# A change to a kernel

A Trainium2 kernel in raw Bass. Each change is traced through the code before it is run; then its result is given, and at the end why.

## The inputs

From the reference program:

~~~python
kernel_name = 'mk_prb_d1_jaxref_r8_8e6943'
~~~

The reference program's inputs, by name, type and shape:

~~~text
L0_attn_x: float32 [2, 1024, 128]
L0_attn_wq: float32 [1024, 128]
L0_attn_w_kv_down: float32 [64, 128]
L0_attn_w_k_up: float32 [1024, 64]
L0_attn_w_v_up: float32 [1024, 64]
L0_attn_wo: float32 [128, 1024]
L0_ffn_gate_weight: float32 [16, 128]
L0_ffn_expert_up: float32 [16, 128, 64]
L0_ffn_expert_down: float32 [16, 64, 128]
L0_ffn_shared_up: float32 [128, 256]
L0_ffn_shared_down: float32 [256, 128]
~~~

## The kernel

This version passes the check below. Parts that the changes do not touch are left out, as marked.

~~~python
from contextlib import ExitStack
import numpy as np
import concourse.bass as bass
from concourse import mybir
f32 = mybir.dt.float32
f32r = mybir.dt.float32r
bf16 = mybir.dt.bfloat16
ALU = mybir.AluOpType
ACT = mybir.ActivationFunctionType
AX = mybir.AxisListType
P = 128
B, S, D = 2, 1024, 128
HEADS, HD, LAT = 16, 64, 64
TILES = B * S // P
QB = S // P
QUADS = HEADS // 4
UNITS = B * QUADS
HALF = HD // 2
E, EI, SI = 16, 64, 256
CH = (E * EI + SI) // P
ECH = E * EI // P
GROUPS, TOPG, TOPK = 4, 2, 4
SCALING = 2.5
EPS = 1e-5
TB = 512
LONG, SHORT = [7, 6, 5, 4], [0, 1, 2, 3]
RING = 8
LAG = 3
SLOTS = LAG + 1
PAIRS = 2
GRPS = 4 * PAIRS * UNITS
FAST = 7
SLOW = QB + 1 - FAST
def unit_of(k):
    return k // 8
def pair_of(k):
    return k % 8 // 4
def blocks_of(k, r):
    return (LONG if r < 2 else SHORT)[k % 4] + 1
def ring_col(k, r):
    return k % RING * 4 + r
QW = S // 4
PIECES = 8
EARLY = [6, 5]
LATER = sum(EARLY)
def early_pieces(w, k):
    return [sum(EARLY[:w]) + k] if k < EARLY[w] else []
def pieces_at(k):
    return [k + LATER] if 0 <= k < PIECES * UNITS - LATER else []
def quarter(e):
    return slice(e % 4 * QW, e % 4 * QW + QW)
def rope_bank(e):
    return 6 + e % 2 if e < LATER else 7
PAD = E // 2
BLOCKS = B * S // TB
PASSES, PASS_CH, DOWN_LAG = B * S // (2 * TB), 2 * ECH, 2
STACK = 16
SWAPS = 4 * 16
RING4 = 4
def block_kernel(nc, x, wq, w_token, w_kup, w_vup, wo, e_up, e_down, s_up, s_down,
                 c_rope, c_ident, c_mask, c_sel, c_lower, out):
    ctx = ExitStack()
    with ctx:
        def sb(name, shape, dt, into=ctx):
            return into.enter_context(nc.sbuf_tensor(name, shape, dt))
        def sem(name):
            return ctx.enter_context(nc.semaphore(name))
        acc = sb("acc", [P, TILES, P], f32)
        rope = sb("rope", [P, 2, S], f32)
        xT = sb("xT", [P, B * S], f32)
        lT = sb("lT", [P, B * S], f32r)
        wqT = sb("wqT", [P, 2 * QUADS, P], f32)
        wkT = sb("wkT", [P, 2 * QUADS, 2, P], f32r)
        lat = sb("lat", [P, TILES, LAT], f32)
        latp = sb("latp", [P, TILES, LAT], f32)
        mix = sb("mix", [P, HEADS // 2, P], f32)
        ident = sb("ident", [P, P], f32)
        identb = sb("identb", [P, P], bf16)
        mask = sb("mask", [P, S], bf16)
        prod = sb("prod", [P, 2, 2, 2, QW], f32)
# ... lines 81 to 85 left out
        first = ExitStack()
        with first:
            xn = sb("xn", [P, TILES, P], f32, first)
            wq_raw = sb("wq_raw", [P, 2 * QUADS, P], f32, first)
        roped = [roped0, sb("roped1", [P, 2, 2, S], f32)]
        early = ExitStack()
        with early:
# ... lines 93 to 96 left out
            wk_raw = sb("wk_raw", [P, 2 * QUADS, P], f32, early)
            wv_raw = sb("wv_raw", [P, HEADS // 2, LAT], f32, early)
            woT = sb("woT", [P, HEADS // 2, P], f32, early)
            comb3 = sb("comb3", [P, TILES, P], bf16, early)
            sel_raw = sb("sel_raw", [P, ECH * P], f32, early)
            lower = sb("lower", [P, E, E], f32, early)
            mask_raw = sb("mask_raw", [P, P], f32, early)
            token2 = sb("token2", [P, 2 * LAT + E], f32, early)
# ... lines 105 to 109 left out
            up = sb("up", [P, CH * P], f32, early)
            down = sb("down", [P, CH, P], f32, early)
            sel = sb("sel", [P, ECH, P], bf16, early)
            cT = sb("cT", [P, B * S], bf16, early)
        prob = [[sb(f"prob{s}{a}", [P, (QB + 1) * P], f32) for a in range(2)] for s in range(2)]
        zig = [sb(f"zig{s}", [P, 4, 2, FAST, 32], f32) for s in range(RING4)]
        fastT = [sb(f"fastT{s}", [P, 4, 2, FAST, 32], f32) for s in range(RING4)]
        slowT = [sb(f"slowT{s}", [P, 2, SLOW, P], f32) for s in range(SLOTS)]
        oT = [sb(f"oT{s}", [P, 2 * P], f32) for s in range(2)]
        scaled = [sb(f"scaled{s}", [P, 2, 2, P], f32) for s in range(2)]
        ps = ctx.enter_context(nc.psum_tensor("ps", [P, 8, TB], f32))
        def long_ps(a):
            return ps[:, 2 * a:2 * a + 2, :].rearrange("p a n -> p (a n)")
        def row_ps(k, r):
            width = blocks_of(k, r) * P
            return long_ps(r)[:, 0:width] if r < 2 else ps[:, r - 2, 0:width]
        def row_sb(k, r):
            lo = 0 if r < 2 else blocks_of(k, 0) * P
            return prob[k % 2][r % 2][:, lo:lo + blocks_of(k, r) * P]
        def packed_blocks(k):
            return [(r, kb) for r in (0, 2) for kb in range(blocks_of(k, r))]
        in_ident, in_consts, in_token, in_wq, in_wk, in_wv, in_rope, in_exp = map(
            sem, "in_ident in_consts in_token in_wq in_wk in_wv in_rope in_exp".split())
        in_x = [sem("in_x0"), sem("in_x1")]
        zeroed, ln_var, ln_std, ln_done, dve_own = map(sem, "zeroed ln_var ln_std ln_done dve_own".split())
        consts_cast, first_pe, first_act, first_dve = map(
            sem, "consts_cast first_pe first_act first_dve".split())
        comb_done, combT_pe, combT_done = map(sem, "comb_done combT_pe combT_done".split())
        up_pe, silu_act, gated, down_pe, added, shared_up, shared_act, shared_down, shared_out_done = map(
            sem, "up_pe silu_act gated down_pe added shared_up shared_act shared_down shared_out_done".split())
        long_done, short_done, max_done, exp_done, rden_done = map(
            sem, "long_done short_done max_done exp_done rden_done".split())
        slow_pe, slow_act, zig_done, pv_done, o_done, proj_pe, scaled_done, ad_done = map(
            sem, "slow_pe slow_act zig_done pv_done o_done proj_pe scaled_done ad_done".split())
        rope_pe, rope_dve, rot_done, stored = map(sem, "rope_pe rope_dve rot_done stored".split())
        in_fast = [sem(f"in_fast{s}") for s in range(RING4)]
        in_latp = sem("in_latp")
        in_first = [sem("in_first0"), sem("in_first1")]
# ... lines 148 to 150 left out
        def _(sp):
            sp.dma_start(acc[:, 0:QB, :], x[:, 0:QB, :]).then_inc(in_x[0], 16)
            sp.dma_start(ident[:], c_ident).then_inc(in_ident, 16)
            sp.dma_start(woT[:].rearrange("p c n -> p (c n)"), wo).then_inc(in_wv, 16)
            sp.dma_start(wv_raw[:].rearrange("p c l -> p (c l)"), w_vup).then_inc(in_wv, 16)
            sp.dma_start(lower[:], c_lower).then_inc(in_consts, 16)
            sp.dma_start(mask_raw[:], c_mask).then_inc(in_consts, 16)
            sp.dma_start(sel_raw[:], c_sel).then_inc(in_consts, 16)
            sp.dma_start(rope[:], c_rope).then_inc(in_rope, 16)
            def stack(n, p):
                for q in range(2):
                    sp.dma_start(qk[p][:, q, :], roped[n % 2][bass.ds(p, HD, step=2), q]).then_inc(in_first[p], 16)
            def exchange(k):
                s = k % RING4
                sp.wait_ge(zig_done, 2 * k + 2)
                if k >= RING4:
                    sp.wait_ge(pv_done, k - RING4 + 1)
                for qi in range(4):
                    sp.dma_start(fastT[s][:, qi], zig[s][32 * qi:32 * qi + 32]).then_inc(in_fast[s], 16)
            sp.wait_ge(first_act, 9)
            for c in range(4):
                sp.dma_start(latp[bass.ds(c, 32, step=4)], lat[32 * c:32 * c + 32]).then_inc(in_latp, 16)
            sp.wait_ge(rot_done, PIECES)
            for p in range(PAIRS):
                stack(0, p)
            out_tiles = out.rearrange("b (i p) d -> p (b i) d", p=P)
            def stack_half(n, p, q):
                sp.dma_start(qk[p][:, q, :], roped[n % 2][bass.ds(p, HD, step=2), q]).then_inc(in_qk[p], 16)
            for k in range(GRPS):
                exchange(k)
# ... lines 181 to 207 left out
        def _(pe):
            def done(ins):
                ins.then_inc(first_pe, 1)
            def keep_busy(count):
                for _ in range(count):
                    nc.tensor.matmul(ps[:, 6, 0:P], ident[:], ident[:], start=True, stop=True)
# ... lines 214 to 219 left out
            def latents(c):
                bank = (7, 0, 1, 2)[c]
                pe.wait_ge(first_act, c + 4)
                done(nc.tensor.matmul(ps[:, bank, :], token2[:, 0:P], xT[:, c * TB:(c + 1) * TB],
                                      start=True, stop=True))
# ... lines 225 to 248 left out
            def rotary(e):
                n, z = e // PIECES, e % PIECES
                tokens = bass.ds(n // QUADS * S + z % 4 * QW, QW)
                for t in range(2):
                    to = ps[:, rope_bank(e), t * QW:(t + 1) * QW]
                    w = 2 * (n % QUADS) + t
                    if z < 4:
                        last = nc.tensor.matmul(to, wqT[:, w, :], xT[:, tokens], start=True, stop=True)
                    else:
                        nc.tensor.matmul(to, wkT[:, w, 0, :], lT[:, tokens], start=True, stop=False)
                        last = nc.tensor.matmul(to, wkT[:, w, 1, :], lT[:, tokens], start=False, stop=True)
                last.then_inc(rope_pe, 1)
            pe.wait_ge(in_exp, 64)
            for b in range(BLOCKS + 1):
                for c in range(CH - ECH):
# ... lines 264 to 281 left out
                if b <= 2:
                    pe.wait_ge(first_act, 13 + b)
                else:
                    pe.wait_ge(shared_out_done, b - 2)
                for i in range(TB // P):
                    for c in range(CH - ECH):
                        last = nc.tensor.matmul(ps[:, 3 + (b - 1) % 2, i * P:(i + 1) * P],
                                                hid_shared[:, (b - 1) % 2, c, i * P:(i + 1) * P],
                                                down[:, ECH + c, :], start=(c == 0), stop=(c == CH - ECH - 1))
                last.then_inc(shared_down, 1)
            pe.wait_ge(first_dve, 6)
            pe.wait_ge(combT_done, 1)
            pe.wait_ge(shared_out_done, BLOCKS)
            def scores(k, r, chunk):
                p, width = pair_of(k), blocks_of(k, r) * P
                rows = slice(width - P, width)
                lo, hi = chunk * TB, min(chunk * TB + TB, width)
                ended = hi == width
                for a in range(2):
                    half = slice(HD * a, HD * a + HD)
                    to = long_ps(a)[:, lo:hi] if r == 0 else ps[:, a, lo:hi]
                    mm = nc.tensor.matmul(to, qk[p][half, 0, rows], qk[p][half, 1, lo:hi], start=True, stop=True)
                    if ended:
                        mm.then_inc(long_done if r == 0 else short_done, 1)
            def long_scores(k):
                if k:
                    pe.wait_ge(max_done, 4 * k)
                if k % 4 == 0:
                    n, p = unit_of(k), pair_of(k)
                    if n:
                        pe.wait_ge(in_qk[p], 2 * STACK * n)
                    else:
                        pe.wait_ge(in_first[p], 2 * STACK)
                for chunk in range(2):
                    scores(k, 0, chunk)
            def short_scores(k):
                pe.wait_ge(max_done, 4 * k + 1)
                scores(k, 2, 0)
            def turn_slow(k):
                pe.wait_ge(exp_done, 4 * k + 4)
                if k:
                    pe.wait_ge(slow_act, k)
                else:
                    pe.wait_ge(added, 2 * BLOCKS)
                for a in range(2):
                    for n in range(SLOW):
                        at = FAST + n
                        last = nc.tensor.transpose(ps[:, 4, (SLOW * a + n) * P:(SLOW * a + n + 1) * P],
                                                   prob[k % 2][a][:, at * P:(at + 1) * P], ident[:])
                last.then_inc(slow_pe, 1)
            def products(k):
                s, first = k % RING4, QB * (unit_of(k) // QUADS)
                pe.wait_ge(slow_act, k + 1)
                pe.wait_ge(in_fast[s], SWAPS * (k // RING4 + 1))
                if k == 0:
                    pe.wait_ge(in_latp, 64)
                if k:
                    pe.wait_ge(o_done, k)
                for at, (r, kb) in enumerate(packed_blocks(k)):
                    for a in range(2):
                        to = ps[HD * a:HD * a + HD, 6, (r // 2) * P:(r // 2 + 1) * P]
                        if at < FAST:
                            values, probs = latp, fastT[s][:, :, a, at, :]
                        else:
                            values, probs = lat, slowT[k % SLOTS][:, a, at - FAST, :]
                        last = nc.tensor.matmul(to, values[:, first + kb, :], probs, start=(at == 0),
                                                stop=(at == QB))
                last.then_inc(pv_done, 1)
            def project(k):
                m0 = unit_of(k) % QUADS * 2 + pair_of(k)
                pe.wait_ge(o_done, k + 1)
                pe.wait_ge(rope_dve, min(k + LAG + 1 + LATER, PIECES * UNITS))
                if k:
                    pe.wait_ge(scaled_done, 4 * k)
                for c in range(2):
                    for a in range(2):
                        half = slice(HD * a, HD * a + HD)
                        last = nc.tensor.matmul(ps[:, 7 - 2 * a, c * P:(c + 1) * P],
                                                oT[k % 2][half, c * P:(c + 1) * P], mix[half, m0, :],
                                                start=True, stop=True)
                        if c == 1:
                            last.then_inc(proj_pe, 1)
            for w in range(PASSES):
                for k in range(PASS_CH + DOWN_LAG):
# ... lines 366 to 384 left out
                    if d >= 0:
# ... lines 386 to 389 left out
                        for i in range(TB // P):
                            last = nc.tensor.matmul(ps[:, 4 + d // ECH, i * P:(i + 1) * P],
                                                    hid[:, c, i * P:(i + 1) * P], down[:, c, :],
                                                    start=(c == 0 and i == 0), stop=(c == ECH - 1 and i == TB // P - 1))
                        last.then_inc(down_pe, 1)
            for k in range(-1, GRPS + LAG + 1):
                if 0 <= k and k + 1 < GRPS:
                    long_scores(k + 1)
                if k >= LAG + 1:
                    project(k - LAG - 1)
                if 0 <= k < GRPS:
                    turn_slow(k)
                if k + 1 < GRPS:
                    short_scores(k + 1)
                for e in pieces_at(k):
                    if k >= LAG + 1:
                        pe.wait_ge(scaled_done, 4 * (k - LAG - 1) + 2)
                    pe.wait_ge(rope_dve, e)
                    rotary(e)
                if LAG <= k < GRPS + LAG:
                    products(k - LAG)
        @block.scalar
        def _(act):
            def copy(dst, src, scale=1.0):
                return nc.scalar.activation(dst, src, ACT.Copy, scale=scale)
            def copied(ins):
                ins.then_inc(first_act, 1)
            def bank4(bank):
                return ps[:, bank, :].rearrange("p (c n) -> p c n", c=4)
            act.dma_start(acc[:, QB:, :], x[:, QB:, :]).then_inc(in_x[1], 16)
            act.dma_start(token2[:], w_token).then_inc(in_token, 16)
            for half in range(2):
                act.dma_start(wk_raw[LAT * half:LAT * half + LAT].rearrange("p c m -> p (c m)"),
                              w_kup).then_inc(in_wk, 16)
            act.dma_start(wq_raw[:].rearrange("p c m -> p (c m)"), wq).then_inc(in_wq, 16)
            act.dma_start(up[:, E * EI:], s_up).then_inc(in_exp, 16)
            act.dma_start(down[:, ECH:, :], s_down.rearrange("(c p) h -> p c h", p=P)).then_inc(in_exp, 16)
            act.dma_start(up[:, 0:E * EI].rearrange("p (e i) -> p e i", i=EI),
                          e_up.rearrange("e h i -> h e i")).then_inc(in_exp, 16)
            act.dma_start(down[:, 0:ECH, :], e_down.rearrange("(c f) i h -> (f i) c h", f=2)).then_inc(in_exp, 16)
            act.wait_ge(ln_var, 1)
            nc.scalar.activation(std[:, 1, :], std[:, 0, :], ACT.Sqrt).then_inc(ln_std, 1)
            act.wait_ge(in_wk, 32)
            for half in range(2):
                copied(copy(wkT[:, 4 * half:4 * half + 4, 0, :], wk_raw[:, 4 * half:4 * half + 4, :]))
            act.wait_ge(in_wq, 16)
            copied(copy(wqT[:], wq_raw[:], HD ** -0.5))
            for b, bank in enumerate((7, 0, 1, 2)):
                act.wait_ge(first_pe, max(2 * b, 1))
                copied(copy(xT[:, b * TB:(b + 1) * TB], ps[:, bank, :]))
            by_token = ps[:, 3:7, 0:4 * (LAT + E)].rearrange("p b (i n) -> p b i n", i=4)
# ... lines 441 to 450 left out
            for b in range(BLOCKS + 1):
                for c in range(CH - ECH):
                    if b == BLOCKS:
                        break
                    act.wait_ge(shared_up, 2 * b + c + 1)
                    if b >= 2:
                        act.wait_ge(shared_down, b - 1)
                    nc.scalar.activation(hid_shared[:, b % 2, c, :], ps[:, 5 + c, :], ACT.Silu).then_inc(shared_act, 1)
                if b == BLOCKS:
                    act.wait_ge(combT_pe, 1)
                    for half in range(2):
                        last = copy(cT[:, half * S:(half + 1) * S], ps[:, 5 + half, :].bitcast(bf16))
                    last.then_inc(combT_done, 1)
                if b:
                    act.wait_ge(shared_down, b)
                    copy(shared_out[:, 4 * b - 4:4 * b, :], bank4(3 + (b - 1) % 2)).then_inc(shared_out_done, 1)
            for w in range(PASSES):
                for k in range(PASS_CH):
# ... lines 469 to 472 left out
            def copy_output(k):
                act.wait_ge(pv_done, k + 1)
                if k >= 2:
                    act.wait_ge(proj_pe, 2 * (k - 1))
                copy(oT[k % 2][:], ps[:, 6, 0:2 * P]).then_inc(o_done, 1)
            def scale_rows(k):
                act.wait_ge(rden_done, k + 1)
                if k >= 2:
                    act.wait_ge(ad_done, 2 * (k - 1))
                for a in range(2):
                    act.wait_ge(proj_pe, 2 * k + a + 1)
                    for c in range(2):
                        col = ring_col(k, 2 * c + a)
                        copy(scaled[k % 2][:, a, 1 - c, :], ps[:, 7 - 2 * a, c * P:(c + 1) * P],
                             rden[:, col:col + 1]).then_inc(scaled_done, 1)
            def softmax_exp(k, r):
                col = ring_col(k, r)
                act.wait_ge(max_done, 4 * k + r + 1)
                row = row_sb(k, r)
                nc.scalar.activation(row, row, ACT.Exp, bias=negmax[:, col:col + 1], scale=-1.0,
                                     accum_out=den[:, col:col + 1]).then_inc(exp_done, 1)
            def copy_slow(k):
                act.wait_ge(slow_pe, k + 1)
                if k >= SLOTS:
                    act.wait_ge(pv_done, k - SLOTS + 1)
                copy(slowT[k % SLOTS][:], ps[:, 4, :].rearrange("p (a c n) -> p a c n", a=2, c=SLOW)).then_inc(slow_act, 1)
            for k in range(-1, GRPS + LAG + 1):
                if k >= LAG + 1:
                    scale_rows(k - LAG - 1)
                if k + 1 < GRPS:
                    softmax_exp(k + 1, 0)
                    softmax_exp(k + 1, 1)
                if 0 <= k < GRPS:
                    copy_slow(k)
                if LAG <= k < GRPS + LAG:
                    copy_output(k - LAG)
                if k + 1 < GRPS:
# ... lines 510 to 512 left out
        def _(dve):
            own = [0]
            def then(ins):
                own[0] += 1
                ins.then_inc(dve_own, 1)
                dve.wait_ge(dve_own, own[0])
# ... lines 519 to 533 left out
            for i in range(TILES):
                nc.vector.tensor_scalar(xn[:, i, :], acc[:, i, :], mv[:, i, 0:1], std[:, 0, i:i + 1],
                                        ALU.subtract, ALU.mult).then_inc(ln_done, 1)
            def turn(e):
                if e >= 2:
                    dve.wait_ge(rot_done, e - 1)
                dve.wait_ge(rope_pe, e + 1)
                halves_ = ps[:, rope_bank(e), :].rearrange("p (t n) -> p t n", t=2)
                nc.vector.tensor_tensor(prod[:, e % 2], halves_.unsqueeze(2).broadcast_to([P, 2, 2, QW]),
                                        rope[:, :, quarter(e)].unsqueeze(1).broadcast_to([P, 2, 2, QW]),
                                        ALU.mult).then_inc(rope_dve, 1)
            dve.wait_ge(first_act, 8)
            G = TILES * GROUPS
            r_ = [route[:, n, :] for n in range(8)]
# ... lines 548 to 562 left out
            def ranks(vals, n, over, ties, low_n, result):
                v = vals.rearrange("p (t e) -> p t e", e=n)
                other = v.unsqueeze(2).broadcast_to([P, TILES, n, n])
                this = v.unsqueeze(3).broadcast_to([P, TILES, n, n])
                nc.vector.tensor_tensor(over, other, this, ALU.is_gt)
                then(nc.vector.tensor_tensor(ties, other, this, ALU.is_equal))
                then(nc.vector.tensor_tensor(ties, ties, low_n.unsqueeze(1).broadcast_to([P, TILES, n, n]), ALU.mult))
                then(nc.vector.tensor_tensor(over, over, ties, ALU.add))
                then(nc.vector.tensor_reduce(result.rearrange("p (t e) -> p t e", e=n), over, AX.X, ALU.add))
# ... lines 572 to 619 left out
            def add_down(w, block_):
                dve.wait_ge(added, BLOCKS)
                dve.wait_ge(down_pe, w * PASS_CH + (block_ + 1) * ECH)
                rows = acc[:, bass.ds(w * (2 * TB // P) + block_ * (TB // P), TB // P), :]
                nc.vector.tensor_tensor(rows, rows, ps[:, 4 + block_, :].rearrange("p (c n) -> p c n", c=4),
                                        ALU.add).then_inc(added, 1)
            for c, bank in enumerate((7, 0, 1, 2)):
                dve.wait_ge(first_act, 10 + c)
                rows, cols = slice(LAT, 2 * LAT), slice(c * TB, (c + 1) * TB)
                nc.vector.tensor_tensor(lT[rows, cols], ps[rows, bank, :], lT[rows, cols].bitcast(f32),
                                        ALU.subtract).then_inc(first_dve, 1)
            for half in range(2):
                dve.wait_ge(first_act, 1 + half)
                chunks = slice(4 * half, 4 * half + 4)
                nc.vector.tensor_tensor(wkT[:, chunks, 1, :], wk_raw[:, chunks, :],
                                        wkT[:, chunks, 0, :].bitcast(f32), ALU.subtract).then_inc(first_dve, 1)
            dve.wait_ge(in_rope, 16)
            def row_max(k, r):
                col, width = ring_col(k, r), blocks_of(k, r) * P
                if r < 2:
                    dve.wait_ge(long_done, 2 * k + r + 1)
                else:
                    dve.wait_ge(short_done, 2 * k + r - 1)
                if k >= 2:
                    dve.wait_ge(slow_pe, k - 1)
                    dve.wait_ge(zig_done, 2 * (k - 2) + r % 2 + 1)
                nc.vector.tensor_tensor_reduce(row_sb(k, r), row_ps(k, r), mask[:, S - width:], -1.0, 3e38,
                                               ALU.add, ALU.min,
                                               accum_out=negmax[:, col:col + 1]).then_inc(max_done, 1)
            def reciprocals(k):
                cols = slice(ring_col(k, 0), ring_col(k, 0) + 4)
                dve.wait_ge(exp_done, 4 * k + 4)
                nc.vector.reciprocal(rden[:, cols], den[:, cols]).then_inc(rden_done, 1)
            def turn_fast(k, a):
                dve.wait_ge(exp_done, 4 * k + a + 3)
                if k >= RING4:
                    dve.wait_ge(in_fast[k % RING4], SWAPS * (k // RING4))
                nc.vector.transpose(zig[k % RING4][:, :, a].rearrange("p c b n -> p b c n"),
                                    prob[k % 2][a][:, 0:FAST * P].rearrange("p (b c n) -> p b c n", b=FAST, c=4))\
                    .then_inc(zig_done, 1)
            for w in range(PASSES):
                for k in range(PASS_CH):
                    dve.wait_ge(silu_act, w * PASS_CH + k + 1)
                    nc.vector.tensor_tensor(hid[:, k % ECH, :], hid[:, k % ECH, :], ps[:, 2 + k % 2, :],
                                            ALU.mult).then_inc(gated, 1)
                    for e in early_pieces(w, k):
                        turn(e)
# ... lines 667 to 672 left out
            for k in range(-1, GRPS):
                if 0 <= k and k + 1 < GRPS:
                    row_max(k + 1, 0)
                    row_max(k + 1, 1)
                if k + 1 < GRPS:
                    row_max(k + 1, 2)
                    row_max(k + 1, 3)
                for e in pieces_at(k):
                    turn(e)
                if k >= 0:
                    turn_fast(k, 0)
                    turn_fast(k, 1)
                    reciprocals(k)
        @block.gpsimd
        def _(pool):
            nc.gpsimd.memset(comb3[:], 0.0)
            nc.gpsimd.memset(prefix[:, :, :, 0:PAD], 0.0).then_inc(zeroed, 1)
            pool.wait_ge(in_ident, 16)
            nc.gpsimd.tensor_copy(identb[:], ident[:]).then_inc(consts_cast, 1)
            pool.wait_ge(in_consts, 16 * 3)
            nc.gpsimd.memset(mask[:, 0:S - P], 0.0)
            nc.gpsimd.tensor_copy(mask[:, S - P:], mask_raw[:]).then_inc(consts_cast, 1)
            nc.gpsimd.tensor_copy(sel[:].rearrange("p c n -> p (c n)"), sel_raw[:]).then_inc(consts_cast, 1)
            for b in range(BLOCKS):
                pool.wait_ge(shared_out_done, b + 1)
                rows = acc[:, 4 * b:4 * b + 4, :]
                nc.gpsimd.tensor_tensor(rows, rows, shared_out[:, 4 * b:4 * b + 4, :], ALU.add).then_inc(added, 1)
            def rotate(e):
                n, z = e // PIECES, e % PIECES
                pool.wait_ge(rope_dve, e + 1)
                if n >= 2 and z == 0:
                    for p in range(PAIRS):
                        if n == 2:
                            pool.wait_ge(in_first[p], 2 * STACK)
                        else:
                            pool.wait_ge(in_qk[p], 2 * STACK * (n - 2))
                x1, x2 = prod[:, e % 2, 0], prod[:, e % 2, 1]
                to = roped[n % 2][:, z // 4, :, quarter(e)]
                nc.gpsimd.tensor_tensor(to[:, 0, :], x1[:, 0, :], x2[:, 1, :], ALU.subtract)
                nc.gpsimd.tensor_tensor(to[:, 1, :], x2[:, 0, :], x1[:, 1, :], ALU.add).then_inc(rot_done, 1)
            def add_head(k, a):
                lower_i, gap = SHORT[k % 4], LONG[k % 4] - SHORT[k % 4]
                rows = acc[:, bass.ds(unit_of(k) // QUADS * QB + lower_i, 2, step=gap), :]
                if 2 * k + a:
                    pool.wait_ge(ad_done, 2 * k + a)
                pool.wait_ge(scaled_done, 4 * k + 2 * a + 2)
                nc.gpsimd.tensor_tensor(rows, rows, scaled[k % 2][:, a], ALU.add).then_inc(ad_done, 1)
            for e in range(LATER):
                rotate(e)
# ... lines 722 to 728 left out
def kernel(L0_attn_x, L0_attn_wq, L0_attn_w_kv_down, L0_attn_w_k_up, L0_attn_w_v_up, L0_attn_wo,
           L0_ffn_gate_weight, L0_ffn_expert_up, L0_ffn_expert_down, L0_ffn_shared_up, L0_ffn_shared_down):
    import concourse.bacc as bacc
    from concourse.bass_utils import run_bass_kernel_spmd
    inv_freq = (np.float32(1.0) / np.float32(10000.0) ** (np.arange(0, HD, 2, dtype=np.float32) / np.float32(HD)))
    angle = (np.arange(S, dtype=np.float32)[None, :] * inv_freq[:, None]).astype(np.float32)
    rope = np.stack([np.cos(angle), np.sin(angle)], 1).astype(np.float32)
    rope = np.ascontiguousarray(rope[np.arange(P) // 2 % HALF])
    def by_quad(rows):
        return rows.reshape(QUADS, 2, 2, 2, HALF, -1).transpose(0, 3, 2, 4, 1, 5).reshape(rows.shape)
    def chunks(rows):
        return rows.reshape(HEADS // 2, P, -1).transpose(1, 0, 2).reshape(P, -1)
    w_down = np.asarray(L0_attn_w_kv_down)
# ... lines 742 to 758 left out
    for name in list(arrays):
        a = np.ascontiguousarray(arrays[name])
        arrays[name] = a
        args.append(nc.dram_tensor(name, a.shape, mybir.dt.from_np(a.dtype), kind="ExternalInput").ap())
    args.append(nc.dram_tensor("out", (B, S, D), f32, kind="ExternalOutput").ap())
# ... lines 764 to 767 left out
~~~

## The check

Each version is built for the chip and then run in the instruction-level simulator with its race detector on. The run must end, and the outputs must be finite and agree with the reference within bounds. A version can fail by a data race, a semaphore race, a deadlock, NaN or inf, wrong values, a read of memory that it has not written, or a refusal by the build. The simulator fills memory that was never written with NaN and refuses most reads of bytes that still belong to an earlier tile.

## Change 1, to the kernel above

~~~diff
--- before.py
+++ after.py
@@ -26,11 +26,8 @@
 LONG, SHORT = [7, 6, 5, 4], [0, 1, 2, 3]
 RING = 8
 LAG = 3
-SLOTS = LAG + 1
 PAIRS = 2
 GRPS = 4 * PAIRS * UNITS
-FAST = 7
-SLOW = QB + 1 - FAST
 def unit_of(k):
     return k // 8
 def pair_of(k):
@@ -50,13 +47,14 @@
 def quarter(e):
     return slice(e % 4 * QW, e % 4 * QW + QW)
 def rope_bank(e):
-    return 6 + e % 2 if e < LATER else 7
+    return 6 + e % 2 if e < LATER else 4
 PAD = E // 2
 BLOCKS = B * S // TB
 PASSES, PASS_CH, DOWN_LAG = B * S // (2 * TB), 2 * ECH, 2
 STACK = 16
 SWAPS = 4 * 16
 RING4 = 4
+ZIGS = 3
 def block_kernel(nc, x, wq, w_token, w_kup, w_vup, wo, e_up, e_down, s_up, s_down,
                  c_rope, c_ident, c_mask, c_sel, c_lower, out):
     ctx = ExitStack()
@@ -66,12 +64,11 @@
         def sem(name):
             return ctx.enter_context(nc.semaphore(name))
         acc = sb("acc", [P, TILES, P], f32)
-        rope = sb("rope", [P, 2, S], f32)
+        rope = sb("rope", [P, 3, S], f32)
         xT = sb("xT", [P, B * S], f32)
         lT = sb("lT", [P, B * S], f32r)
         wqT = sb("wqT", [P, 2 * QUADS, P], f32)
         wkT = sb("wkT", [P, 2 * QUADS, 2, P], f32r)
-        lat = sb("lat", [P, TILES, LAT], f32)
         latp = sb("latp", [P, TILES, LAT], f32)
         mix = sb("mix", [P, HEADS // 2, P], f32)
         ident = sb("ident", [P, P], f32)
@@ -98,7 +95,7 @@
             wv_raw = sb("wv_raw", [P, HEADS // 2, LAT], f32, early)
             woT = sb("woT", [P, HEADS // 2, P], f32, early)
             comb3 = sb("comb3", [P, TILES, P], bf16, early)
-            sel_raw = sb("sel_raw", [P, ECH * P], f32, early)
+            lat = sb("lat", [P, TILES, LAT], f32, early)
             lower = sb("lower", [P, E, E], f32, early)
             mask_raw = sb("mask_raw", [P, P], f32, early)
             token2 = sb("token2", [P, 2 * LAT + E], f32, early)
@@ -110,11 +107,14 @@
             up = sb("up", [P, CH * P], f32, early)
             down = sb("down", [P, CH, P], f32, early)
             sel = sb("sel", [P, ECH, P], bf16, early)
+            once = ExitStack()
+            with once:
+                sel_raw = sb("sel_raw", [P, ECH * P], f32, once)
             cT = sb("cT", [P, B * S], bf16, early)
         prob = [[sb(f"prob{s}{a}", [P, (QB + 1) * P], f32) for a in range(2)] for s in range(2)]
-        zig = [sb(f"zig{s}", [P, 4, 2, FAST, 32], f32) for s in range(RING4)]
-        fastT = [sb(f"fastT{s}", [P, 4, 2, FAST, 32], f32) for s in range(RING4)]
-        slowT = [sb(f"slowT{s}", [P, 2, SLOW, P], f32) for s in range(SLOTS)]
+        zig = [sb(f"zig{s}", [P, 4, 2, QB + 1, 32], f32) for s in range(ZIGS)]
+        fastT = [sb(f"fastT{s}", [P, 4, 2, QB + 1, 32], f32) for s in range(RING4)]
+        raw = sb("raw", [P, 2, 2, QW], f32)
         oT = [sb(f"oT{s}", [P, 2 * P], f32) for s in range(2)]
         scaled = [sb(f"scaled{s}", [P, 2, 2, P], f32) for s in range(2)]
         ps = ctx.enter_context(nc.psum_tensor("ps", [P, 8, TB], f32))
@@ -128,20 +128,26 @@
             return prob[k % 2][r % 2][:, lo:lo + blocks_of(k, r) * P]
         def packed_blocks(k):
             return [(r, kb) for r in (0, 2) for kb in range(blocks_of(k, r))]
+        def turns(e):
+            two = rope[:, 0:2, quarter(e)]
+            return bass.AP(two.tensor, two.offset, [two.ap[0], [S, 2], two.ap[1], two.ap[2]])
+        def lat_rows(c):
+            return xn[LAT:].rearrange("p i d -> p (i d)")[:, c * TB:(c + 1) * TB]
         in_ident, in_consts, in_token, in_wq, in_wk, in_wv, in_rope, in_exp = map(
             sem, "in_ident in_consts in_token in_wq in_wk in_wv in_rope in_exp".split())
         in_x = [sem("in_x0"), sem("in_x1")]
         zeroed, ln_var, ln_std, ln_done, dve_own = map(sem, "zeroed ln_var ln_std ln_done dve_own".split())
-        consts_cast, first_pe, first_act, first_dve = map(
-            sem, "consts_cast first_pe first_act first_dve".split())
+        consts_cast, first_pe, first_act, low_done, lat_act = map(
+            sem, "consts_cast first_pe first_act low_done lat_act".split())
         comb_done, combT_pe, combT_done = map(sem, "comb_done combT_pe combT_done".split())
         up_pe, silu_act, gated, down_pe, added, shared_up, shared_act, shared_down, shared_out_done = map(
             sem, "up_pe silu_act gated down_pe added shared_up shared_act shared_down shared_out_done".split())
         long_done, short_done, max_done, exp_done, rden_done = map(
             sem, "long_done short_done max_done exp_done rden_done".split())
-        slow_pe, slow_act, zig_done, pv_done, o_done, proj_pe, scaled_done, ad_done = map(
-            sem, "slow_pe slow_act zig_done pv_done o_done proj_pe scaled_done ad_done".split())
-        rope_pe, rope_dve, rot_done, stored = map(sem, "rope_pe rope_dve rot_done stored".split())
+        zig_done, pv_done, o_done, proj_pe, scaled_done, ad_done = map(
+            sem, "zig_done pv_done o_done proj_pe scaled_done ad_done".split())
+        rope_pe, rope_dve, rope_act, rope_pool, rot_done, stored = map(
+            sem, "rope_pe rope_dve rope_act rope_pool rot_done stored".split())
         in_fast = [sem(f"in_fast{s}") for s in range(RING4)]
         in_latp = sem("in_latp")
         in_first = [sem("in_first0"), sem("in_first1")]
@@ -156,6 +162,11 @@
             sp.dma_start(lower[:], c_lower).then_inc(in_consts, 16)
             sp.dma_start(mask_raw[:], c_mask).then_inc(in_consts, 16)
             sp.dma_start(sel_raw[:], c_sel).then_inc(in_consts, 16)
+            sp.dma_start(up[:, E * EI:], s_up).then_inc(in_exp, 16)
+            sp.dma_start(down[:, ECH:, :], s_down.rearrange("(c p) h -> p c h", p=P)).then_inc(in_exp, 16)
+            sp.dma_start(up[:, 0:E * EI].rearrange("p (e i) -> p e i", i=EI),
+                         e_up.rearrange("e h i -> h e i")).then_inc(in_exp, 16)
+            sp.dma_start(down[:, 0:ECH, :], e_down.rearrange("(c f) i h -> (f i) c h", f=2)).then_inc(in_exp, 16)
             sp.dma_start(rope[:], c_rope).then_inc(in_rope, 16)
             def stack(n, p):
                 for q in range(2):
@@ -165,8 +176,8 @@
                 sp.wait_ge(zig_done, 2 * k + 2)
                 if k >= RING4:
                     sp.wait_ge(pv_done, k - RING4 + 1)
-                for qi in range(4):
-                    sp.dma_start(fastT[s][:, qi], zig[s][32 * qi:32 * qi + 32]).then_inc(in_fast[s], 16)
+                for qi in (0, 2, 1, 3):
+                    sp.dma_start(fastT[s][:, qi], zig[k % ZIGS][32 * qi:32 * qi + 32]).then_inc(in_fast[s], 16)
             sp.wait_ge(first_act, 9)
             for c in range(4):
                 sp.dma_start(latp[bass.ds(c, 32, step=4)], lat[32 * c:32 * c + 32]).then_inc(in_latp, 16)
@@ -251,7 +262,9 @@
                 tokens = bass.ds(n // QUADS * S + z % 4 * QW, QW)
                 for t in range(2):
                     to = ps[:, rope_bank(e), t * QW:(t + 1) * QW]
-                    w = 2 * (n % QUADS) + t
+                    w = 2 * (n % QUADS) + 1 - t
+                    if e == 4:
+                        pe.wait_ge(low_done, 6)
                     if z < 4:
                         last = nc.tensor.matmul(to, wqT[:, w, :], xT[:, tokens], start=True, stop=True)
                     else:
@@ -289,7 +302,6 @@
                                                 hid_shared[:, (b - 1) % 2, c, i * P:(i + 1) * P],
                                                 down[:, ECH + c, :], start=(c == 0), stop=(c == CH - ECH - 1))
                 last.then_inc(shared_down, 1)
-            pe.wait_ge(first_dve, 6)
             pe.wait_ge(combT_done, 1)
             pe.wait_ge(shared_out_done, BLOCKS)
             def scores(k, r, chunk):
@@ -317,40 +329,23 @@
             def short_scores(k):
                 pe.wait_ge(max_done, 4 * k + 1)
                 scores(k, 2, 0)
-            def turn_slow(k):
-                pe.wait_ge(exp_done, 4 * k + 4)
-                if k:
-                    pe.wait_ge(slow_act, k)
-                else:
-                    pe.wait_ge(added, 2 * BLOCKS)
-                for a in range(2):
-                    for n in range(SLOW):
-                        at = FAST + n
-                        last = nc.tensor.transpose(ps[:, 4, (SLOW * a + n) * P:(SLOW * a + n + 1) * P],
-                                                   prob[k % 2][a][:, at * P:(at + 1) * P], ident[:])
-                last.then_inc(slow_pe, 1)
             def products(k):
                 s, first = k % RING4, QB * (unit_of(k) // QUADS)
-                pe.wait_ge(slow_act, k + 1)
                 pe.wait_ge(in_fast[s], SWAPS * (k // RING4 + 1))
                 if k == 0:
                     pe.wait_ge(in_latp, 64)
+                    pe.wait_ge(rope_dve, LATER)
                 if k:
                     pe.wait_ge(o_done, k)
                 for at, (r, kb) in enumerate(packed_blocks(k)):
                     for a in range(2):
                         to = ps[HD * a:HD * a + HD, 6, (r // 2) * P:(r // 2 + 1) * P]
-                        if at < FAST:
-                            values, probs = latp, fastT[s][:, :, a, at, :]
-                        else:
-                            values, probs = lat, slowT[k % SLOTS][:, a, at - FAST, :]
-                        last = nc.tensor.matmul(to, values[:, first + kb, :], probs, start=(at == 0),
-                                                stop=(at == QB))
+                        last = nc.tensor.matmul(to, latp[:, first + kb, :], fastT[s][:, :, a, at, :],
+                                                start=(at == 0), stop=(at == QB))
                 last.then_inc(pv_done, 1)
             def project(k):
                 m0 = unit_of(k) % QUADS * 2 + pair_of(k)
                 pe.wait_ge(o_done, k + 1)
-                pe.wait_ge(rope_dve, min(k + LAG + 1 + LATER, PIECES * UNITS))
                 if k:
                     pe.wait_ge(scaled_done, 4 * k)
                 for c in range(2):
@@ -397,15 +392,14 @@
                     long_scores(k + 1)
                 if k >= LAG + 1:
                     project(k - LAG - 1)
-                if 0 <= k < GRPS:
-                    turn_slow(k)
+                for e in pieces_at(k):
+                    if e > LATER:
+                        pe.wait_ge(rope_act, e - LATER)
+                    else:
+                        pe.wait_ge(added, 2 * BLOCKS)
+                    rotary(e)
                 if k + 1 < GRPS:
                     short_scores(k + 1)
-                for e in pieces_at(k):
-                    if k >= LAG + 1:
-                        pe.wait_ge(scaled_done, 4 * (k - LAG - 1) + 2)
-                    pe.wait_ge(rope_dve, e)
-                    rotary(e)
                 if LAG <= k < GRPS + LAG:
                     products(k - LAG)
         @block.scalar
@@ -422,11 +416,6 @@
                 act.dma_start(wk_raw[LAT * half:LAT * half + LAT].rearrange("p c m -> p (c m)"),
                               w_kup).then_inc(in_wk, 16)
             act.dma_start(wq_raw[:].rearrange("p c m -> p (c m)"), wq).then_inc(in_wq, 16)
-            act.dma_start(up[:, E * EI:], s_up).then_inc(in_exp, 16)
-            act.dma_start(down[:, ECH:, :], s_down.rearrange("(c p) h -> p c h", p=P)).then_inc(in_exp, 16)
-            act.dma_start(up[:, 0:E * EI].rearrange("p (e i) -> p e i", i=EI),
-                          e_up.rearrange("e h i -> h e i")).then_inc(in_exp, 16)
-            act.dma_start(down[:, 0:ECH, :], e_down.rearrange("(c f) i h -> (f i) c h", f=2)).then_inc(in_exp, 16)
             act.wait_ge(ln_var, 1)
             nc.scalar.activation(std[:, 1, :], std[:, 0, :], ACT.Sqrt).then_inc(ln_std, 1)
             act.wait_ge(in_wk, 32)
@@ -456,6 +445,8 @@
                     if b >= 2:
                         act.wait_ge(shared_down, b - 1)
                     nc.scalar.activation(hid_shared[:, b % 2, c, :], ps[:, 5 + c, :], ACT.Silu).then_inc(shared_act, 1)
+                if b < BLOCKS:
+                    copy(lat_rows(b), ps[LAT:, (7, 0, 1, 2)[b], :]).then_inc(lat_act, 1)
                 if b == BLOCKS:
                     act.wait_ge(combT_pe, 1)
                     for half in range(2):
@@ -491,19 +482,20 @@
                 row = row_sb(k, r)
                 nc.scalar.activation(row, row, ACT.Exp, bias=negmax[:, col:col + 1], scale=-1.0,
                                      accum_out=den[:, col:col + 1]).then_inc(exp_done, 1)
-            def copy_slow(k):
-                act.wait_ge(slow_pe, k + 1)
-                if k >= SLOTS:
-                    act.wait_ge(pv_done, k - SLOTS + 1)
-                copy(slowT[k % SLOTS][:], ps[:, 4, :].rearrange("p (a c n) -> p a c n", a=2, c=SLOW)).then_inc(slow_act, 1)
+            def copy_rope(e):
+                act.wait_ge(rope_pe, e + 1)
+                if e >= LATER + 2:
+                    act.wait_ge(rope_pool, e - LATER - 1)
+                copy(raw[:, e % 2], ps[:, rope_bank(e), :].rearrange("p (t n) -> p t n", t=2)).then_inc(rope_act, 1)
             for k in range(-1, GRPS + LAG + 1):
                 if k >= LAG + 1:
                     scale_rows(k - LAG - 1)
                 if k + 1 < GRPS:
                     softmax_exp(k + 1, 0)
+                for e in pieces_at(k):
+                    copy_rope(e)
+                if k + 1 < GRPS:
                     softmax_exp(k + 1, 1)
-                if 0 <= k < GRPS:
-                    copy_slow(k)
                 if LAG <= k < GRPS + LAG:
                     copy_output(k - LAG)
                 if k + 1 < GRPS:
@@ -540,8 +532,7 @@
                 dve.wait_ge(rope_pe, e + 1)
                 halves_ = ps[:, rope_bank(e), :].rearrange("p (t n) -> p t n", t=2)
                 nc.vector.tensor_tensor(prod[:, e % 2], halves_.unsqueeze(2).broadcast_to([P, 2, 2, QW]),
-                                        rope[:, :, quarter(e)].unsqueeze(1).broadcast_to([P, 2, 2, QW]),
-                                        ALU.mult).then_inc(rope_dve, 1)
+                                        turns(e), ALU.mult).then_inc(rope_dve, 1)
             dve.wait_ge(first_act, 8)
             G = TILES * GROUPS
             r_ = [route[:, n, :] for n in range(8)]
@@ -623,16 +614,6 @@
                 rows = acc[:, bass.ds(w * (2 * TB // P) + block_ * (TB // P), TB // P), :]
                 nc.vector.tensor_tensor(rows, rows, ps[:, 4 + block_, :].rearrange("p (c n) -> p c n", c=4),
                                         ALU.add).then_inc(added, 1)
-            for c, bank in enumerate((7, 0, 1, 2)):
-                dve.wait_ge(first_act, 10 + c)
-                rows, cols = slice(LAT, 2 * LAT), slice(c * TB, (c + 1) * TB)
-                nc.vector.tensor_tensor(lT[rows, cols], ps[rows, bank, :], lT[rows, cols].bitcast(f32),
-                                        ALU.subtract).then_inc(first_dve, 1)
-            for half in range(2):
-                dve.wait_ge(first_act, 1 + half)
-                chunks = slice(4 * half, 4 * half + 4)
-                nc.vector.tensor_tensor(wkT[:, chunks, 1, :], wk_raw[:, chunks, :],
-                                        wkT[:, chunks, 0, :].bitcast(f32), ALU.subtract).then_inc(first_dve, 1)
             dve.wait_ge(in_rope, 16)
             def row_max(k, r):
                 col, width = ring_col(k, r), blocks_of(k, r) * P
@@ -641,7 +622,6 @@
                 else:
                     dve.wait_ge(short_done, 2 * k + r - 1)
                 if k >= 2:
-                    dve.wait_ge(slow_pe, k - 1)
                     dve.wait_ge(zig_done, 2 * (k - 2) + r % 2 + 1)
                 nc.vector.tensor_tensor_reduce(row_sb(k, r), row_ps(k, r), mask[:, S - width:], -1.0, 3e38,
                                                ALU.add, ALU.min,
@@ -652,10 +632,10 @@
                 nc.vector.reciprocal(rden[:, cols], den[:, cols]).then_inc(rden_done, 1)
             def turn_fast(k, a):
                 dve.wait_ge(exp_done, 4 * k + a + 3)
-                if k >= RING4:
-                    dve.wait_ge(in_fast[k % RING4], SWAPS * (k // RING4))
-                nc.vector.transpose(zig[k % RING4][:, :, a].rearrange("p c b n -> p b c n"),
-                                    prob[k % 2][a][:, 0:FAST * P].rearrange("p (b c n) -> p b c n", b=FAST, c=4))\
+                if k >= ZIGS:
+                    dve.wait_ge(in_fast[(k - ZIGS) % RING4], SWAPS * ((k - ZIGS) // RING4 + 1))
+                nc.vector.transpose(zig[k % ZIGS][:, :, a].rearrange("p c b n -> p b c n"),
+                                    prob[k % 2][a][:].rearrange("p (b c n) -> p b c n", b=QB + 1, c=4))\
                     .then_inc(zig_done, 1)
             for w in range(PASSES):
                 for k in range(PASS_CH):
@@ -674,13 +654,12 @@
                 if 0 <= k and k + 1 < GRPS:
                     row_max(k + 1, 0)
                     row_max(k + 1, 1)
+                if k >= 0:
+                    turn_fast(k, 0)
                 if k + 1 < GRPS:
                     row_max(k + 1, 2)
                     row_max(k + 1, 3)
-                for e in pieces_at(k):
-                    turn(e)
                 if k >= 0:
-                    turn_fast(k, 0)
                     turn_fast(k, 1)
                     reciprocals(k)
         @block.gpsimd
@@ -693,23 +672,40 @@
             nc.gpsimd.memset(mask[:, 0:S - P], 0.0)
             nc.gpsimd.tensor_copy(mask[:, S - P:], mask_raw[:]).then_inc(consts_cast, 1)
             nc.gpsimd.tensor_copy(sel[:].rearrange("p c n -> p (c n)"), sel_raw[:]).then_inc(consts_cast, 1)
+            for half in range(2):
+                pool.wait_ge(first_act, 1 + half)
+                chunks = slice(4 * half, 4 * half + 4)
+                nc.gpsimd.tensor_tensor(wkT[:, chunks, 1, :], wk_raw[:, chunks, :],
+                                        wkT[:, chunks, 0, :].bitcast(f32), ALU.subtract).then_inc(low_done, 1)
             for b in range(BLOCKS):
+                pool.wait_ge(lat_act, b + 1)
+                pool.wait_ge(low_done, b + 2)
+                if b:
+                    pool.wait_ge(added, b)
+                low = lT[LAT:, b * TB:(b + 1) * TB]
+                nc.gpsimd.tensor_tensor(low, lat_rows(b), low.bitcast(f32), ALU.subtract).then_inc(low_done, 1)
+                pool.wait_ge(low_done, b + 3)
                 pool.wait_ge(shared_out_done, b + 1)
                 rows = acc[:, 4 * b:4 * b + 4, :]
                 nc.gpsimd.tensor_tensor(rows, rows, shared_out[:, 4 * b:4 * b + 4, :], ALU.add).then_inc(added, 1)
             def rotate(e):
                 n, z = e // PIECES, e % PIECES
-                pool.wait_ge(rope_dve, e + 1)
+                if e < LATER:
+                    pool.wait_ge(rope_dve, e + 1)
+                else:
+                    pool.wait_ge(rope_act, e - LATER + 1)
+                    pool.wait_ge(rot_done, e - 1)
+                    nc.gpsimd.tensor_tensor(prod[:, e % 2], raw[:, e % 2].unsqueeze(2).broadcast_to([P, 2, 2, QW]),
+                                            turns(e), ALU.mult).then_inc(rope_pool, 1)
+                    pool.wait_ge(rope_pool, e - LATER + 1)
                 if n >= 2 and z == 0:
                     for p in range(PAIRS):
                         if n == 2:
                             pool.wait_ge(in_first[p], 2 * STACK)
                         else:
                             pool.wait_ge(in_qk[p], 2 * STACK * (n - 2))
-                x1, x2 = prod[:, e % 2, 0], prod[:, e % 2, 1]
-                to = roped[n % 2][:, z // 4, :, quarter(e)]
-                nc.gpsimd.tensor_tensor(to[:, 0, :], x1[:, 0, :], x2[:, 1, :], ALU.subtract)
-                nc.gpsimd.tensor_tensor(to[:, 1, :], x2[:, 0, :], x1[:, 1, :], ALU.add).then_inc(rot_done, 1)
+                nc.gpsimd.tensor_tensor(roped[n % 2][:, z // 4, :, quarter(e)], prod[:, e % 2, 0], prod[:, e % 2, 1],
+                                        ALU.add).then_inc(rot_done, 1)
             def add_head(k, a):
                 lower_i, gap = SHORT[k % 4], LONG[k % 4] - SHORT[k % 4]
                 rows = acc[:, bass.ds(unit_of(k) // QUADS * QB + lower_i, 2, step=gap), :]
@@ -732,7 +728,7 @@
     from concourse.bass_utils import run_bass_kernel_spmd
     inv_freq = (np.float32(1.0) / np.float32(10000.0) ** (np.arange(0, HD, 2, dtype=np.float32) / np.float32(HD)))
     angle = (np.arange(S, dtype=np.float32)[None, :] * inv_freq[:, None]).astype(np.float32)
-    rope = np.stack([np.cos(angle), np.sin(angle)], 1).astype(np.float32)
+    rope = np.stack([-np.sin(angle), np.cos(angle), np.sin(angle)], 1).astype(np.float32)
     rope = np.ascontiguousarray(rope[np.arange(P) // 2 % HALF])
     def by_quad(rows):
         return rows.reshape(QUADS, 2, 2, 2, HALF, -1).transpose(0, 3, 2, 4, 1, 5).reshape(rows.shape)
~~~

### Trace

1. Hunks in order.
 - Constants: `SLOTS`, `FAST` and `SLOW` go. `rope_bank(e)` is 4 for e>=11, and `ZIGS = 3`.
 - SBUF: `rope` gets 3 rows, and `lat` moves from `ctx` into `early`. `sel_raw` moves into `once`, so `cT` takes its bytes. `zig` becomes 3 slots and `fastT` 4 slots, both with 9 blocks. `slowT` goes and `raw` is new.
 - Helpers `turns` and `lat_rows` (on `xn`). Semaphores `low_done`, `lat_act`, `rope_act` and `rope_pool` are added; `first_dve` and `slow_*` go.
 - SP: expert loads arrive, and `exchange` reads `zig[k % ZIGS]`.
 - PE: halves are swapped, `low_done` is waited at e==4, `turn_slow` goes, `products` uses only `latp`, and the late rotary uses bank 4.
 - ACT: `lat_rows` copies and `copy_rope`.
 - DVE: low-part subtractions and late `turn` go; `turn_fast` is reordered.
 - Pool: low parts, late products and one add per rotation. Host: rope is [-sin, cos, sin].

2. Rotation values. `turns(e)` has steps [S,2],[S,2],[1,QW], so entry (t,j) reads rope row t+j. With `w = ... + 1 - t`, t=0 holds x2 and t=1 holds x1. The products are -x2·sin, x2·cos, x1·cos and x1·sin. Adding over t gives x1·cos-x2·sin and x2·cos+x1·sin, as before. Largest index is row 2 of 3, so it stays in bounds.

3. Fast path for all blocks. `prob` has 9·128 columns, matching `b=QB + 1`. The exchange puts zig partition j, chunk c at fastT partition 4j+c. `latp[bass.ds(c, 32, step=4)]` places lat row 32c+j at the same partition. Values agree.

4. Zig slots. At k=3, `turn_fast` waits `in_fast[0] >= 64`, which is exchange(0), the last reader of zig[0]. At k=7 it waits `in_fast[0] >= 128`, exchange(4), slot 1. At k=63 it waits `in_fast[0] >= 1024`, exchange(60), slot 0. The next increment of the same semaphore needs later `zig_done`, so no stray increment meets a wait.

5. Bank 4. First late piece e=11 at k=0 waits `added >= 8`: four from Pool and four from `add_down`. At e=12 PE waits `rope_act >= 1`. At e=63 it waits 52, which is copy_rope(62). No PE write meets the ACT read. Bank 6: `products(0)` waits `rope_dve >= 11`. Bank 7: project(0) follows products(0) on PE. These close.

6. `raw` and `prod`. copy_rope(13) waits `rope_pool >= 1`, the read of raw[1] by e=11. Pool e=11 waits `rot_done >= 10`, so rotate(9) has read prod[1]; e=12 waits 11. Pool then waits its own `rope_pool` before reading the products. Closed.

7. Low parts. Counts: wkT halves make `low_done` 1 and 2, blocks b=0..3 make 3..6. Block b waits `b + 2`, then `b + 3`. PE waits 6 before e=4, the first use of lT and wkT low parts. ACT's `lat_rows(b)` reads banks 7,0,1,2; PE reuses them after `shared_out_done >= 4`, whose ACT instruction follows all four copies. The copies go into `xn` after PE transposed it (xT copies waited on those transposes). roped1 overlays xn, but Pool writes it in rotate(8), after its own waited low reads. Closed.

8. Can the new waits form a cycle? In trip k, DVE `turn_fast(k, 0)` needs `exp_done >= 4k+3`, from ACT trip k-1. That ACT trip needs copy_rope(k+10), fed by PE trip k-1, and rope_pool k-2, fed by Pool earlier. PE's rotary in trip k needs copy_rope from trip k-1. `short_scores(k+1)` needs only row 0 of k+1, which DVE issues before turn_fast. All visible edges lead backwards. Pool's lines 722 to 728 are left out.

9. Space in bytes. Tail: prob 18432, zig 27648, fastT 36864, raw 4096, oT 2048, scaled 4096 = 93184, up 3072 from 90112. Rope's 4096 cancels the moved lat. Visible base: 68352; two qk 16384 and two roped 32768 if shaped as used; sum 117504. The total is 210688 plus small hidden tensors, against about 208 KiB usable. It probably fits; the hidden declarations prevent an exact total.

10. `lat` in `early`: who overwrites it, and after what? Visible tensors before it in `early` take 14336 bytes, plus hidden lines 93 to 96. The tail starts where `early` starts, and prob, zig and fastT cover offsets 0 to 82944. Given the whole-space limit, about 95 KB exists here and at least 18 KB of early tensors follow lat. So lat falls under prob, zig or fastT.

11. The reader of lat is SP's `dma_start(latp[...], lat[...]).then_inc(in_latp, 16)`. The only printed wait on `in_latp` is PE's `if k == 0` inside products(0), at trip k=3. Before that, DVE has written prob from `row_max(0, ...)` and zig0..2 from `turn_fast`; exchanges have written fastT slots. Their waits are `long_done`, `short_done`, `exp_done` and `zig_done`.

12. Does another chain imply the latp reads ended? PE's first scores wait `in_first`, raised by later DMAs on SP's queue. The Trainium skill's DMA page says completion is not FIFO per issuing engine, so a later DMA's full count does not establish the earlier one. latp also uses 32-partition views while stack covers other shapes. Before the change lat lived in `ctx`, so nothing needed this edge. Only a wait in omitted lines could close it.

13. `cT` over `sel_raw`. ACT writes cT after `combT_pe >= 1`; Pool's cast reads sel_raw and raises consts_cast to 3. The printed ACT lines do not wait for 3. PE's wait before the transposes is in lines left out, so this stays possible.

14. Legality: Pool touches only SBUF; ACT reads PSUM partitions from 64; the patterns have three free dims. No refusal shows.

15. Forecast: arithmetic, banks and slots hold. The fault met first is the unordered reuse of lat's bytes while the latp DMAs are only waited on by PE at products(0), a data race. The cT alias is second. The remaining doubt is whether omitted lines, or the detector's treatment of one DMA queue, order the reads.

Verdict before the run: it fails with a data race (chance of passing: 42 in 100).

### Result

The version passed the check. It also gave the right result on a Trainium2 chip.

## Why change 1 passed

A near version failed with a data race:

~~~text
RaceCondition: Serialization hazard (Pool instruction with Q7 core 4 reading SBUF partitions 64-79 then Pool instruction with Q7 core 0 reading SBUF partitions 64-79): the earlier instruction is Pool instruction #13 and engine Pool is only synchronized with Pool instructions through #4 when the current instruction issues; two Q7 cores both reading, or both writing, the same 16 SBUF partitions at the same time can corrupt data and hang the Pool engine (seen on trn2 hardware). Make the Pool engine wait for the earlier instruction's completion before it issues the current one.
Earlier instruction:
[cut]
~~~

From that version to this one:

~~~diff
--- before.py
+++ after.py
@@ -680,6 +680,10 @@
             for b in range(BLOCKS):
                 pool.wait_ge(lat_act, b + 1)
+                pool.wait_ge(low_done, b + 2)
+                if b:
+                    pool.wait_ge(added, b)
                 low = lT[LAT:, b * TB:(b + 1) * TB]
                 nc.gpsimd.tensor_tensor(low, lat_rows(b), low.bitcast(f32), ALU.subtract).then_inc(low_done, 1)
+                pool.wait_ge(low_done, b + 3)
                 pool.wait_ge(shared_out_done, b + 1)
                 rows = acc[:, 4 * b:4 * b + 4, :]
~~~

The most breakable place is Pool's half-width subtraction `low = lT[LAT:, ...]`, set between full-width Pool instructions. Cores count from the operand's start partition, so at start 64 core 0 serves 64-79. In a full-width instruction core 4 serves them. Pool instructions are no barrier between cores, as the GPSIMD page states; the two-core hazard itself comes from the message.

The message's order, core 4 then core 0, means full width followed by half width. In the near version the first half-width Pool instruction is `low` at b=0, and the nearest full-width one before it is the second `wkT` subtraction: that is the pair the message fits. An `acc` add followed by the next `low` is a later pair of the same kind. At b=0, `pool.wait_ge(low_done, b + 2)` waits for 2, so both `wkT` halves have completed. At b=1 to 3, `pool.wait_ge(added, b)` waits for the previous full-width `acc` add. After each `low`, `pool.wait_ge(low_done, b + 3)`, values 3 to 6, protects the opposite order. The near version lacked all three waits. DVE cannot supply these early `added` counts, since `add_down` first waits `added` at `BLOCKS`.

The `lat` reuse also holds. The `latp` DMAs and the later `stack` DMAs each use k=16. By the DMA page, each engine's semaphore write lands only after its earlier writes. So `in_first` at 32, required before the first scores, implies the `latp` copies ended.

The trace in hindsight. Step 12 went wrong. It took "completion is not FIFO per issuing engine" as covering this pair, but the page's example is a later k=1 DMA against an earlier k=16 one. The `latp` copies have 32 partitions on each side; `stack` has a 64-partition source and a 128-partition destination, so k is 16 for both. The strongly ordered increments on all 16 engines then cover the earlier copies, and `pe.wait_ge(in_first[p], 2 * STACK)` precedes the scores that let DVE write `prob` and `zig`. Step 15 built the forecast on that error.

Step 7 recounted `low_done` correctly but asked only about data dependencies. It never asked why Pool waits on its own `added` and `low_done` when the operands start at partition 64, so the real danger was not tested; step 14 checked only memories and shapes.

Step 13's `cT` suspicion is not shown as a fault: this version passed, and the lines that would order the `sel_raw` read are left out.

To carry over. When a Pool instruction starting at partition 64 is placed beside full-width ones, check for a completion wait on both sides. Before calling a later DMA's count insufficient, compute k for both DMAs and check which engines its increments cover.
